# Filler matmuls on the tensor engine to keep its clock up from the last attention rounds into the first expert tile

A Trainium2 kernel in raw Bass, reviewed for correctness before it was run.

## The reference

~~~python
import numpy as np
import jax
import jax.numpy as jnp
def _softmax(x, axis=-1):
    return jax.nn.softmax(x, axis=axis)
def _gelu(x):
    return jax.nn.gelu(x, approximate=True)
def _silu(x):
    return jax.nn.silu(x)
def _sigmoid(x):
    return jax.nn.sigmoid(x)
def _layernorm(x, axis=-1, eps=1e-05):
    m = jnp.mean(x, axis=axis, keepdims=True)
    v = jnp.var(x, axis=axis, keepdims=True)
    return (x - m) / jnp.sqrt(v + eps)
def _scatter_add(tgt, idx, src, axis=0):
    return tgt.at[idx].add(src)
def _segment_sum(src, seg, n):
    return jax.ops.segment_sum(src, seg, n)
kernel_name = 'mk_xattn_ffn_d1_seqx_r4_db2129'
def setup_inputs(seed: int=0):
    np.random.seed(seed)
    _w = jnp.asarray
    def _rec_inputs():
        import jax
        import jax.numpy as jnp
        _rk = jax.random.key(seed)
        x = -0.0005207 + 1.001 * jax.random.normal(jax.random.fold_in(_rk, 1), (16, 256, 256), jnp.float32)
        _lenS = 256 - jax.random.randint(jax.random.fold_in(_rk, 7), (16,), 0, max(1, 256 // 4) + 1, jnp.int32)
        _lenS2 = 77 - jax.random.randint(jax.random.fold_in(_rk, 8), (16,), 0, max(1, 77 // 4) + 1, jnp.int32)
        _ctx_1024P = jax.random.normal(jax.random.fold_in(_rk, 11), (16, 16, 256), jnp.float32)
        _ctx_1024c = jax.random.dirichlet(jax.random.fold_in(_rk, 511), 0.3 * jnp.ones((16,), jnp.float32), (16, 77))
        _ctx_1024t = jnp.einsum('bsk,bkd->bsd', _ctx_1024c, _ctx_1024P)
        _ctx_1024t = _ctx_1024t * jax.lax.rsqrt(jnp.mean(jnp.square(_ctx_1024t)) + 1e-12) * 0.953939
        ctx_1024 = 4.13588e-05 + 0.999923 * (_ctx_1024t + 0.3 * jax.random.normal(jax.random.fold_in(_rk, 611), (16, 77, 256), jnp.float32))
        return (x, ctx_1024)
    x, ctx_1024 = _rec_inputs()
    def _L0_xattn_setup():
        import jax, jax.numpy as jnp
        import numpy as np
        WIDTH = 256
        DATA_WIDTH = 256
        HEADS = 16
        INIT_SCALE = 0.02
        key = jax.random.key(seed)
        ks = jax.random.split(key, 8)
        x = jax.random.normal(ks[0], (2, 256, WIDTH), dtype=jnp.float32)
        data = jax.random.normal(ks[1], (2, 1024, DATA_WIDTH), dtype=jnp.float32)
        Wq = jax.random.normal(ks[2], (WIDTH, WIDTH), dtype=jnp.float32) * INIT_SCALE
        bq = jnp.zeros((WIDTH,), dtype=jnp.float32)
        Wkv = jax.random.normal(ks[3], (DATA_WIDTH, 2 * WIDTH), dtype=jnp.float32) * INIT_SCALE
        bkv = jnp.zeros((2 * WIDTH,), dtype=jnp.float32)
        Wp = jax.random.normal(ks[4], (WIDTH, WIDTH), dtype=jnp.float32) * INIT_SCALE
        bp = jnp.zeros((WIDTH,), dtype=jnp.float32)
        return {'x': x, 'data': data, 'Wq': Wq, 'bq': bq, 'Wkv': Wkv, 'bkv': bkv, 'Wp': Wp, 'bp': bp}
    _L0_xattn_all = _L0_xattn_setup()
    _L0_xattn_in = {k: v for k, v in _L0_xattn_all.items() if k in ('Wq', 'bq', 'Wkv', 'bkv', 'Wp', 'bp')}
    del _L0_xattn_all
    def _L0_ffn_setup():
        import jax, jax.numpy as jnp
        import numpy as np
        D, H, E, K = (256, 1024, 8, 2)
        B, T = (2, 512)
        def _layernorm(x, g, b, eps=1e-05):
            mu = jnp.mean(x, axis=-1, keepdims=True)
            var = jnp.mean(jnp.square(x - mu), axis=-1, keepdims=True)
            return (x - mu) * jax.lax.rsqrt(var + eps) * g + b
        def _expert(x, g, b, W1, b1, W2, b2, Wo, bo):
            x = _layernorm(x, g, b)
            x1 = x @ W1 + b1
            x2 = jnp.clip(x @ W2 + b2, -20.0, 20.0)
            hidden = jnp.clip(x1 * (x2 * jax.nn.sigmoid(x2)), -10000.0, 10000.0)
            return jnp.clip(hidden @ Wo + bo, -10000.0, 10000.0)
        key = jax.random.key(seed)
        ks = jax.random.split(key, 6)
        s = 0.02
        return {'x': jax.random.normal(ks[0], (B, T, D), jnp.float32), 'ln_g': jnp.ones((D,), jnp.float32), 'ln_b': jnp.zeros((D,), jnp.float32), 'router_w': jax.random.normal(ks[1], (D, E), jnp.float32) * s, 'eg': jnp.ones((E, D), jnp.float32), 'eb': jnp.zeros((E, D), jnp.float32), 'W1': jax.random.normal(ks[2], (E, D, H), jnp.float32) * s, 'b1': jnp.zeros((E, H), jnp.float32), 'W2': jax.random.normal(ks[3], (E, D, H), jnp.float32) * s, 'b2': jnp.zeros((E, H), jnp.float32), 'Wo': jax.random.normal(ks[4], (E, H, D), jnp.float32) * s, 'bo': jnp.zeros((E, D), jnp.float32)}
    _L0_ffn_all = _L0_ffn_setup()
    _L0_ffn_in = {k: v for k, v in _L0_ffn_all.items() if k in ('ln_g', 'ln_b', 'router_w', 'eg', 'eb', 'W1', 'b1', 'W2', 'b2', 'Wo', 'bo')}
    del _L0_ffn_all
    return {'x': x, 'ctx_1024': ctx_1024, 'L0_xattn_Wq': _L0_xattn_in['Wq'], 'L0_xattn_bq': _L0_xattn_in['bq'], 'L0_xattn_Wkv': _L0_xattn_in['Wkv'], 'L0_xattn_bkv': _L0_xattn_in['bkv'], 'L0_xattn_Wp': _L0_xattn_in['Wp'], 'L0_xattn_bp': _L0_xattn_in['bp'], 'L0_ffn_ln_g': _L0_ffn_in['ln_g'], 'L0_ffn_ln_b': _L0_ffn_in['ln_b'], 'L0_ffn_router_w': _L0_ffn_in['router_w'], 'L0_ffn_eg': _L0_ffn_in['eg'], 'L0_ffn_eb': _L0_ffn_in['eb'], 'L0_ffn_W1': _L0_ffn_in['W1'], 'L0_ffn_b1': _L0_ffn_in['b1'], 'L0_ffn_W2': _L0_ffn_in['W2'], 'L0_ffn_b2': _L0_ffn_in['b2'], 'L0_ffn_Wo': _L0_ffn_in['Wo'], 'L0_ffn_bo': _L0_ffn_in['bo']}
def reference(x, ctx_1024, L0_xattn_Wq, L0_xattn_bq, L0_xattn_Wkv, L0_xattn_bkv, L0_xattn_Wp, L0_xattn_bp, L0_ffn_ln_g, L0_ffn_ln_b, L0_ffn_router_w, L0_ffn_eg, L0_ffn_eb, L0_ffn_W1, L0_ffn_b1, L0_ffn_W2, L0_ffn_b2, L0_ffn_Wo, L0_ffn_bo):
    import jax
    import jax.numpy as jnp
    def _L0_xattn_ref(x, data, Wq, bq, Wkv, bkv, Wp, bp):
        import jax, jax.numpy as jnp
        import numpy as np
        WIDTH = 256
        DATA_WIDTH = 256
        HEADS = 16
        INIT_SCALE = 0.02
        bs, n_ctx, _ = x.shape
        _, n_data, _ = data.shape
        d = WIDTH // HEADS
        q = (x @ Wq + bq).reshape(bs, n_ctx, HEADS, d)
        kv = (data @ Wkv + bkv).reshape(bs, n_data, HEADS, 2 * d)
        k, v = (kv[..., :d], kv[..., d:])
        scale = 1.0 / np.sqrt(d).astype(np.float32)
        scores = jnp.einsum('bqhd,bkhd->bhqk', q, k) * scale
        attn = jax.nn.softmax(scores, axis=-1)
        out = jnp.einsum('bhqk,bkhd->bqhd', attn, v).reshape(bs, n_ctx, WIDTH)
        return out @ Wp + bp
    def _L0_ffn_ref(x, ln_g, ln_b, router_w, eg, eb, W1, b1, W2, b2, Wo, bo):
        import jax, jax.numpy as jnp
        import numpy as np
        D, H, E, K = (256, 1024, 8, 2)
        B, T = (2, 512)
        def _layernorm(x, g, b, eps=1e-05):
            mu = jnp.mean(x, axis=-1, keepdims=True)
            var = jnp.mean(jnp.square(x - mu), axis=-1, keepdims=True)
            return (x - mu) * jax.lax.rsqrt(var + eps) * g + b
        def _expert(x, g, b, W1, b1, W2, b2, Wo, bo):
            x = _layernorm(x, g, b)
            x1 = x @ W1 + b1
            x2 = jnp.clip(x @ W2 + b2, -20.0, 20.0)
            hidden = jnp.clip(x1 * (x2 * jax.nn.sigmoid(x2)), -10000.0, 10000.0)
            return jnp.clip(hidden @ Wo + bo, -10000.0, 10000.0)
        Bb, Tt, Dd = x.shape
        xf = _layernorm(x.reshape(-1, Dd), ln_g, ln_b)
        N = xf.shape[0]
        logits = xf @ router_w
        scores, idx = jax.lax.top_k(logits, K)
        gate = jax.nn.softmax(scores, axis=-1)
        gates_e = jnp.zeros((N, E), xf.dtype).at[jnp.arange(N)[:, None], idx].add(gate)
        def body(acc, p):
            gcol, g, b, w1, bb1, w2, bb2, wo, bbo = p
            return (acc + gcol[:, None] * _expert(xf, g, b, w1, bb1, w2, bb2, wo, bbo), None)
        out, _ = jax.lax.scan(body, jnp.zeros_like(xf), (gates_e.T, eg, eb, W1, b1, W2, b2, Wo, bo))
        return out.reshape(Bb, Tt, Dd)
    x = x + _L0_xattn_ref(_layernorm(x, axis=-1), ctx_1024, L0_xattn_Wq, L0_xattn_bq, L0_xattn_Wkv, L0_xattn_bkv, L0_xattn_Wp, L0_xattn_bp)
    x = x + _L0_ffn_ref(_layernorm(x, axis=-1), L0_ffn_ln_g, L0_ffn_ln_b, L0_ffn_router_w, L0_ffn_eg, L0_ffn_eb, L0_ffn_W1, L0_ffn_b1, L0_ffn_W2, L0_ffn_b2, L0_ffn_Wo, L0_ffn_bo)
    return x
_drawn_inputs = setup_inputs
def setup_inputs(seed=0):
    import zlib
    import numpy as np
    out = dict(_drawn_inputs(seed))
    spreads = {'L0_xattn_bq': (0.0, 2.0),
     'L0_xattn_bkv': (0.0, 0.1),
     'L0_xattn_bp': (0.0, 0.1),
     'L0_ffn_ln_g': (1.0, 0.2),
     'L0_ffn_ln_b': (0.0, 0.327),
     'L0_ffn_eg': (1.0, 0.6),
     'L0_ffn_eb': (0.0, 0.8),
     'L0_ffn_b1': (0.0, 0.8),
     'L0_ffn_b2': (0.0, 0.8),
     'L0_ffn_bo': (0.0, 0.1)}
    factors = {'L0_xattn_Wq': 8.0}
    for name, (base, spread) in spreads.items():
        noise = np.random.default_rng([zlib.crc32(name.encode()), seed]).standard_normal(out[name].shape)
        drawn = base * np.exp(spread * noise) if base else spread * noise
        out[name] = jnp.asarray(drawn.astype(out[name].dtype))
    for name, factor in factors.items():
        out[name] = (out[name] * factor).astype(out[name].dtype)
    return out
~~~

## The kernel before

This version passed the check below.

Parts that the change does not touch are left out, as marked.

~~~python
from contextlib import ExitStack
import numpy as np
import concourse.bass as bass
from concourse import mybir
from concourse.alu_op_type import AluOpType as ALU
F32 = mybir.dt.float32
F32R = mybir.dt.float32r
BF16 = mybir.dt.bfloat16
I32 = mybir.dt.int32
U32 = mybir.dt.uint32
ACTF = mybir.ActivationFunctionType
AXX = mybir.AxisListType.X
P = 128
BATCH, SEQ, D = 16, 256, 256
CTX = 77
HEADS, HD = 16, 16
EXPERTS, HIDDEN = 8, 1024
EPS = 1e-5
CLIP_OUT = 10000.0
CLIP_GATE = 20.0
TOKENS = BATCH * SEQ
NT = TOKENS // P
PAIRS = NT // 2
DC = D // P
HC = HIDDEN // P
HPC = HEADS // DC
HPB = HPC // 2
HALF = HPB * HD
KEYS = HEADS * CTX
KB = -(-KEYS // P)
TAIL = KEYS - (KB - 1) * P
BLOCK_HEADS = 3
VW = HD + 1
WIDTH = 512
ROW_HALF = 256
Z_TOKEN, Z_G1, Z_G2, Z_FIRST, ZW = D, D + 1, D + 2, D + 3, D + 4
CAP = TOKENS + ROW_HALF
ROWS = TOKENS + ROW_HALF
EARLY_TILES = 20
N_EARLY = -(-(2 * P * EARLY_TILES - EXPERTS * (WIDTH - 1)) // WIDTH)
N_QUARTER = 4
MIN_QUARTERS = 2 * TOKENS // P
MAX_QUARTERS = (2 * TOKENS + EXPERTS * (P - 1)) // P
N_FULL = ((MIN_QUARTERS - N_QUARTER) // 2 - EXPERTS) // 2
MIN_HALF = (MIN_QUARTERS - N_QUARTER) // 2 - 2 * N_FULL
MAX_HALF = (MAX_QUARTERS + EXPERTS - 2 * N_QUARTER) // 2 - 2 * N_FULL
N_LATE = N_FULL - N_EARLY
TYPES = ("F" * (N_FULL - MIN_HALF) + "FH" * (MIN_HALF - N_QUARTER - 1) + "FHQ" * N_QUARTER + "FH"
         + "H" * (MAX_HALF - MIN_HALF))
MAX_TILES = len(TYPES)
MIN_TILES = N_FULL + MIN_HALF + N_QUARTER
LAG = 4
HR = 4
UNITS = [8 if t == "F" else 4 for t in TYPES]
CHUNKS = [1 if t == "F" else 2 for t in TYPES]
SUBS = [{"F": 4, "H": 2, "Q": 1}[t] for t in TYPES]
XBANKS = [2 if t == "F" else 1 for t in TYPES]
SPLIT = [j for j, t in enumerate(TYPES) if t != "Q"]
WHOLE = [j for j, t in enumerate(TYPES) if t == "Q"]
# ... lines 60 to 63 left out
THIRD_ORDER = [j for i in SPLIT
# ... lines 65 to 71 left out
UNIT_OF = [(j, u) for j in range(MAX_TILES) for u in range(UNITS[j])]
SPLIT_AT = {"HQF": {0: [(1, 1, 0)], 1: [(1, 1, 1)], 2: [(1, 0, 0)]},
# ... lines 74 to 80 left out
FIRST_PIECES = {EARLY_TILES + 8: [(1, 0)], EARLY_TILES + 9: [(1, 1)],
# ... lines 82 to 86 left out
def rows_at(j):
    return (3, 4, 6, 7) if j == 0 else (3, 4, 5, 6) if TYPES[j] == "F" else (0, 1, 2, 3)
def splits(j, u, more=True):
    kinds = (TYPES[j:] + "H")[0:2]
    if kinds == "HQ":
# ... lines 92 to 102 left out
PIECE = {tiles: split_order(tiles) for tiles in range(MIN_TILES, MAX_TILES + 1)}
def pieces_done(j, w, c=1, more=True):
    return PIECE[MAX_TILES if more else j + 1][j, w, c] + 1
NTHR_E, NTHR_H, NTHR_P = 2 * P * EARLY_TILES // WIDTH, TOKENS // ROW_HALF, TOKENS // WIDTH
C_IDENT = 0
C_TRI = C_IDENT + P
C_IOTA = C_TRI + P
C_VMASK = C_IOTA + P
C_TOKEN = C_VMASK + KB * BLOCK_HEADS
C_THR_E = C_TOKEN + NT
C_THR_H = C_THR_E + NTHR_E
C_THR_P = C_THR_H + NTHR_H
C_BASE = C_THR_P + NTHR_P
C_OFF = C_BASE + EXPERTS
C_ADD = C_OFF + 2 * EXPERTS
C_SIGN = C_ADD + 3
C_END = C_SIGN + 6
X_G, X_B, X_B1, X_B2, X_E = 0, DC, 2 * DC, 2 * DC + HC, 2 * DC + 2 * HC
X_END = X_E + 1
# ... lines 122 to 149 left out
XR, XFR = 10, 4
PR, ZR = 4, 5
MV = 4
SCALE = 1.0 / float(np.sqrt(HD))
FIRST_ROUND, OVERLAP = -5, NT
LAST_ROUND = NT + 8
LATE_GATES = PAIRS - 3
SCORES_OF_BATCH = 8
# ... lines 158 to 179 left out
def build(nc, a, out):
    with ExitStack() as ctx:
        scope = [ctx]
        def sb(name, shape, dt=F32):
            return scope[-1].enter_context(nc.sbuf_tensor(name, shape, dt))
        def sem(name):
            return ctx.enter_context(nc.semaphore(name))
        def sems(name, n):
            return [sem(f"{name}{i}") for i in range(n)]
        z_rows = nc.dram_tensor("z_rows", [EXPERTS * CAP, ZW], F32, kind="Internal").ap()
        v_flat = nc.dram_tensor("v_flat", [BATCH, KEYS, VW], F32, kind="Internal").ap()
# ... lines 191 to 236 left out
        banks = [ctx.enter_context(nc.psum_tensor(f"bank{i}", [P, 512], F32)) for i in range(8)]
# ... lines 238 to 325 left out
        tri = sb("tri", [P, P], BF16)
        ones = sb("ones", [P, P], BF16)
        off = sb("off", [P, 2, EXPERTS], BF16)
        both = sb("both", [P, NT, EXPERTS], BF16)
# ... lines 330 to 343 left out
        whole = [sb(f"whole{i}", [P, 2, HIDDEN]) for i in range(2)]
        score_bank, trans_bank, value_bank, misc_bank = (
            banks[0:3], banks[3:5], banks[5], banks[6:8])
        gate_bank, up_bank, down_bank = (banks[0], banks[3]), (banks[1], banks[4]), banks[5:7]
# ... lines 348 to 374 left out
        def tiles_from(e, tile, count, body, ending):
            if tile + 1 == MAX_TILES:
                body(tile, False)
                ending(tile + 1)
            elif tile + 1 < MIN_TILES:
                body(tile, True)
                tiles_from(e, tile + 1, count, body, ending)
            else:
                with e.If(count < tile + 2):
                    body(tile, False)
                    ending(tile + 1)
                with e.Else():
                    body(tile, True)
                    tiles_from(e, tile + 1, count, body, ending)
        def sync_program(e):
# ... lines 390 to 547 left out
            def write_pads():
                e.wait_ge(pads_known, 1)
                for x in range(EXPERTS):
# ... lines 551 to 554 left out
                    if x == EXPERTS // 2:
                        load_matrix(2, 2)
            def tile(j, more=True):
                if TYPES[j] == "Q" and j == WHOLE[0]:
                    e.wait_ge(quarter_known, 1)
# ... lines 560 to 592 left out
        def pool_program(e):
# ... lines 594 to 651 left out
            def put_rows(p):
# ... lines 653 to 656 left out
                for t in range(2):
                    for k in range(2):
                        e.indirect_dma_start(
                            out=z_rows, out_offset=bass.IndirectOffsetOnAxis(
                                ap=slot[:, 2 * p + t, k:k + 1], axis=0),
                            in_=z[p % ZR][:, t, :], in_offset=None,
                            bounds_check=EXPERTS * CAP - 1, oob_is_err=True).then_inc(
                                f_put[p % ZR], 16)
            for i in range(2):
# ... lines 666 to 698 left out
            def scatter(j):
# ... lines 700 to 704 left out
                for s in range(SUBS[j]):
# ... lines 706 to 708 left out
                    e.indirect_dma_start(
                        out=out, out_offset=bass.IndirectOffsetOnAxis(
                            ap=token[j % 4][:, s:s + 1], axis=0),
                        in_=yo[j % 2][:, s, :], in_offset=None, bounds_check=ROWS - 1,
                        oob_is_err=True, compute_op=ALU.add).then_inc(f_scatter, 16)
            for i in range(FIRST_ROUND, LAST_ROUND + 1):
                if 0 <= i - 3 < NT:
# ... lines 716 to 729 left out
            for p in range(LATE_GATES, PAIRS):
                put_rows(p)
            def tile(j, more=True):
                if more:
                    keep(j + 1)
# ... lines 735 to 744 left out
        def act_program(e):
# ... lines 746 to 1004 left out
            def late(n, last):
                if 0 <= n - 2 < last:
                    high_hidden(n - 2)
                if 0 <= n - 1 < last:
                    silu_gate(n - 1)
            def tile(j, more=True):
                _, at_scale, at_high, _ = rows_at(j)
                for u in range(UNITS[j]):
# ... lines 1013 to 1047 left out
        def dve_program(e):
# ... lines 1049 to 1114 left out
            def normalized(i):
                view = value_bank[:, 0:HEADS * VW].rearrange("p (h d) -> p h d", h=HEADS)
                e.wait_ge(values_mm, i + 1)
                e.reciprocal(recip[i % 2][:, :].unsqueeze(2), view[:, :, HD:VW]).then_inc(
# ... lines 1119 to 1303 left out
            e.tensor_copy(tri[:, :], const[:, C_TRI:C_TRI + P])
            e.memset(ones[:, :], 1.0)
            e.tensor_copy(off[:, :, :], const[:, C_OFF:C_OFF + 2 * EXPERTS].rearrange(
                "p (t x) -> p t x", t=2))
# ... lines 1308 to 1311 left out
            def round_ops(i):
# ... lines 1313 to 1363 left out
                if i == EARLY_TILES + 6:
                    early_counts()
            def low_weights(j, w, c, more=True):
                e.wait_ge(w_high, pieces_done(j, w, c, more))
                if j == 1 and w == 1 and c == 0:
# ... lines 1369 to 1422 left out
                                    ALU.add).then_inc(y_added, 1)
                for s in range(n // 2):
                    e.tensor_tensor(
                        yo[j % 2][:, 2 * s:2 * s + 2, :],
                        down_bank[s][:, :].rearrange("p (s d) -> p s d", d=D),
                        bo_row[j % PR][:, :].unsqueeze(1).broadcast_to([P, 2, D]),
                        ALU.add).then_inc(y_added, 1)
            def clip_out(j):
                y_j = yo[j % 2][:, 0:SUBS[j], :]
                e.wait_ge(y_added, YBANK0[j + 1])
                e.tensor_scalar(y_j, y_j, CLIP_OUT, -CLIP_OUT, ALU.min, ALU.max).then_inc(
                    y_clipped, 1)
            for i in range(FIRST_ROUND, OVERLAP):
                round_ops(i)
            def late(n, last):
                if 0 <= n - 2 < last and TYPES[UNIT_OF[n - 2][0]] != "Q":
                    low_hidden(n - 2)
                if 0 <= n - 1 < last:
                    gated(n - 1)
            def tile(j, more=True):
                at_low = rows_at(j)[3]
                for u in range(UNITS[j]):
                    n = UNIT0[j] + u
                    if more and u == at_low:
                        low_rows(j + 1)
                    if u:
                        for piece in splits(j, u - 1, more):
                            low_weights(*piece, more)
                    elif j:
                        for piece in splits(j - 1, UNITS[j - 1] - 1):
                            low_weights(*piece)
                    late(n, UNIT0[j + 1])
                    clip_gate(n)
                    if u == LAG - 1 and j:
                        finish_tile(j - 1)
                    if outputs_after(j, u) is not None:
                        clip_out(outputs_after(j, u))
                    if j == 0:
                        round_ops(OVERLAP + u)
                        if u == UNITS[0] - 1:
                            count_halves()
                    if j == 1 and u == 0:
                        full_table()
                    if j == 1 and u == 2:
                        half_table()
                    if j == 2 and u == 2:
                        quarter_table()
            def ending(tiles):
                j = tiles - 1
                clip_out(j - 1)
                late(UNIT0[tiles], UNIT0[tiles])
                late(UNIT0[tiles] + 1, UNIT0[tiles])
                e.wait_ge(f_scatter, 16 * SUB0[j - 1])
                for s in range(SUBS[j]):
                    rows = yo[j % 2][:, s, :]
                    e.wait_ge(last_mm, s + 1)
                    e.tensor_tensor(rows, last_bank(j, s)[:, 0:D], bo_row[j % PR][:, :],
                                    ALU.add).then_inc(last_added, 1)
                    e.wait_ge(last_added, s + 1)
                    e.tensor_scalar(rows, rows, CLIP_OUT, -CLIP_OUT, ALU.min, ALU.max).then_inc(
                        last_clipped, 1)
            for j in range(2):
                tile(j)
            count = e.value_load(tile_count[0:1, 0:1], min_val=MIN_TILES, max_val=MAX_TILES)
            tiles_from(e, 2, count, tile, ending)
        def pe_program(e):
            def claim(name, i):
                bank, before = misc[name, i]
                if before:
                    e.wait_ge(*misc_read[before[0]](before[1]))
                return misc_bank[bank]
            def scores(i, m):
                b, s = divmod(i, 2)
                if s == 0 and m == 0:
                    e.wait_ge(q_low, b + 1)
                    e.wait_ge(f_kblocks[b % 2], 16 * HPC * (b // 2 + 1))
                u0 = 4 * i + 2 * m
                if u0 >= 2:
                    e.wait_ge(less_max, u0 - 1)
                for k, (qs, w) in enumerate(((q_h, 0), (q_l, 0), (q_h, 1))):
                    for g in range(2):
                        mm = e.matmul(
                            score_bank[(u0 + g) % 3][:, 0:HPB * CTX],
                            qs[b % 2][g * HALF:(g + 1) * HALF, m, s * P:(s + 1) * P],
                            k_blocks[b % 2][g * HALF:(g + 1) * HALF, w, m, :, :].rearrange(
                                "p h k -> p (h k)"), start=(k == 0), stop=(k == 2))
                        if k == 2:
                            mm.then_inc(scores_mm, 1)
            def transpose_probs(i, g):
                v = 3 * i + g
                ps = trans_bank[v % 2]
                flat = probs[i % 2][:, :, :].rearrange("p h k -> p (h k)")
                if g == 0:
                    e.wait_ge(exp_made, 2 * i + 2)
                if v >= 2:
                    e.wait_ge(probs_t_out, v - 1)
                for j, k in enumerate(range(4 * g, min(4 * g + 4, KB))):
                    size = P if k < KB - 1 else TAIL
                    mm = e.transpose(ps[0:size, j * P:(j + 1) * P], flat[:, k * P:k * P + size],
                                     ident)
                mm.then_inc(probs_t_mm, 1)
            def transpose_ctx(b):
                ps = claim("ctx", b)
                e.wait_ge(f_ctx[b % 2], 16 * (b // 2 + 1))
                for c in range(DC):
                    mm = e.transpose(ps[:, c * CTX:(c + 1) * CTX],
                                     cs[b % 2][:, c * P:(c + 1) * P], ident[0:CTX, 0:CTX])
                mm.then_inc(ctx_t_mm, 1)
            def transpose_attn(i):
                ps = claim("attn", i)
                e.wait_ge(attn_made, i + 1)
                for c in range(DC):
                    mm = e.transpose(ps[:, c * P:(c + 1) * P], attn[i % 2][:, c * P:(c + 1) * P],
                                     ident)
                mm.then_inc(attn_t_mm, 1)
            def queries(b):
                ps = claim("q", b)
                e.wait_ge(xn_t_out, 2 * b + 2)
                if b == 0:
                    e.wait_ge(f_wq, 16)
                for m in range(DC):
                    for c in range(DC):
                        mm = e.matmul(ps[:, m * SEQ:(m + 1) * SEQ], wq[:, c, m * P:(m + 1) * P],
                                      xn_t[b % 2][:, c, :], start=(c == 0), stop=(c == DC - 1))
                mm.then_inc(q_mm, 1)
            def project(i):
                ps = claim("proj", i)
                e.wait_ge(attn_t_out, i + 1)
                if i == 0:
                    e.wait_ge(f_wp, 32)
                for c in range(DC):
                    mm = e.matmul(ps[:, 0:D], attn_t[i % 2][:, c, :], wp[:, c, :], start=(c == 0),
                                  stop=(c == DC - 1))
                mm.then_inc(proj_mm, 1)
            def transpose_xn(i):
                ps = claim("xn", i)
                e.wait_ge(xn_made, i + 1)
                for c in range(DC):
                    mm = e.transpose(ps[:, c * P:(c + 1) * P], xn[i % 2][:, c * P:(c + 1) * P],
                                     ident)
                mm.then_inc(xn_t_mm, 1)
            def values(i):
                b = i // 2
                if i:
                    e.wait_ge(attn_made, i)
                if i % 2 == 0:
                    e.wait_ge(v_spread, 6 * (b + 1))
                for k in range(KB):
                    if k % 4 == 0:
                        e.wait_ge(probs_t_out, 3 * i + k // 4 + 1)
                    first, nh = block_heads(k)
                    size = P if k < KB - 1 else TAIL
                    mm = e.matmul(
                        value_bank[:, first * VW:(first + nh) * VW], probs_t[i % 2][0:size, k, :],
                        v_blocks[b % 2][0:size, k, 0:nh, :].rearrange("p j d -> p (j d)"),
                        start=(k == 0), stop=(k == KB - 1), skip_group_check=True)
                mm.then_inc(values_mm, 1)
            def route_logits(i):
                ps = claim("logits", i)
                e.wait_ge(xf_t_out, i + 1)
                if i == 0:
                    e.wait_ge(f_router, 16)
                for c in range(DC):
                    mm = e.matmul(ps[:, 0:EXPERTS], xf_t[i % 2][:, c, :], router[:, c, :],
                                  start=(c == 0), stop=(c == DC - 1))
                mm.then_inc(logits_mm, 1)
            def keys_values(b):
                ps = claim("k", b)
                e.wait_ge(ctx_t_out, b + 1)
                if b == 0:
                    e.wait_ge(f_kv, 32)
                for m in range(DC):
                    for c in range(DC):
                        mm = e.matmul(ps[:, m * CTX:(m + 1) * CTX], wk[:, c, m * P:(m + 1) * P],
                                      c_t[:, c, :], start=(c == 0), stop=(c == DC - 1))
                mm.then_inc(k_mm, 1)
                ps = claim("v", b)
                for c in range(DC):
                    mm = e.matmul(ps[0:CTX, 0:D], c_t[:, c, :], wv[:, c, :], start=(c == 0),
                                  stop=(c == DC - 1))
                mm.then_inc(v_mm, 1)
            def transpose_xf(i):
                ps = claim("xf", i)
                e.wait_ge(xf_made, i + 1)
                for c in range(DC):
                    mm = e.transpose(ps[:, c * P:(c + 1) * P], xf[i % XFR][:, c * P:(c + 1) * P],
                                     ident)
                mm.then_inc(xf_t_mm, 1)
            def place_pair(p):
                ps = claim("place", p)
                n = 2 * EXPERTS
                e.wait_ge(cum_made, 2 * p + 2)
                e.matmul(ps[:, 0:n], tri[:, :],
                         both[:, 2 * p:2 * p + 2, :].rearrange("p t x -> p (t x)"), start=True,
                         stop=False, skip_group_check=True)
                e.matmul(ps[:, 0:n], ones[:, :], off[:, :, :].rearrange("p t x -> p (t x)"),
                         start=False, stop=False, skip_group_check=True)
                e.matmul(ps[:, 0:n + EXPERTS], ones[:, :],
                         cum[:, 2 * p:2 * p + 3, :].rearrange("p t x -> p (t x)"), start=False,
                         stop=True, skip_group_check=True).then_inc(place_mm, 1)
            def behind_scores(i):
                return 0 <= i + 1 < NT - 1
            def transpose_rows_of_blocks(i):
                if 0 <= i + 3 < NT:
                    transpose_xn(i + 3)
                if 0 <= i - 4 < NT:
                    transpose_xf(i - 4)
            def round_first(i):
                even, nb = i % 2 == 0, i // 2 + 1
                batch = 0 <= nb < BATCH
                if 0 <= i < NT:
                    scores(i, 0)
                if behind_scores(i - 1):
                    transpose_rows_of_blocks(i - 1)
                if 0 <= i - 1 < NT:
                    transpose_probs(i - 1, 0)
                if 0 <= i - 2 < NT:
                    transpose_attn(i - 2)
                if 0 <= i - 1 < NT:
                    transpose_probs(i - 1, 1)
                if batch and even:
                    keys_values(nb)
                if batch and not even:
                    queries(nb)
            def round_second(i):
                if 0 <= i < NT:
                    scores(i, 1)
                if 0 <= i - 1 < NT:
                    transpose_probs(i - 1, 2)
                if 0 <= i - 5 < NT:
                    route_logits(i - 5)
                if 0 <= i - 2 < NT:
                    project(i - 2)
                if i % 2 == 0 and 0 <= i // 2 - 4 < PAIRS:
                    place_pair(i // 2 - 4)
                if 0 <= i - 1 < NT:
                    values(i - 1)
            def round_third(i):
                if i % 2 and 0 <= i // 2 + 2 < BATCH:
                    transpose_ctx(i // 2 + 2)
                if not behind_scores(i):
                    transpose_rows_of_blocks(i)
                if i == NT - 2:
                    transpose_rows(0, (0, 1))
            def transpose_rows(j, cols):
                e.wait_ge(f_zg[j % 2], 16 * (j // 2 + 1))
                for c in cols:
                    if j == 0:
                        claim("rows", c)
                    elif j == 1:
                        e.wait_ge(less_max, 4 * NT)
                        e.wait_ge(rows_scaled, 2 + c)
                    else:
                        e.wait_ge(place_read, PAIRS)
                        e.wait_ge(rows_scaled, 2 * j)
                    for s in range(SUBS[j]):
                        at = (s if TYPES[j] == "F" else c * SUBS[j] + s) * P
                        bank = row_bank(j, c if TYPES[j] == "F" else 0)
                        mm = e.transpose(bank[:, at:at + P], zg[j % 2][:, s, c * P:(c + 1) * P],
                                         ident)
                    if TYPES[j] == "F" or c == DC - 1:
                        mm.then_inc(rows_t_mm, 1)
            def up(n, w, ps, free, done):
                j, u = UNIT_OF[n]
                cols = WIDTH if TYPES[j] == "F" else ROW_HALF
                if n == 0:
                    e.wait_ge(less_max, 4 * NT)
                if n == 1:
                    e.wait_ge(probs_t_out, 3 * NT)
                if u == 0 and TYPES[j] == "Q":
                    e.wait_ge(f_whole[w], 16 * (WHOLE.index(j) + 1))
                    e.wait_ge(rows_high, j + 1)
                elif u == 0:
                    e.wait_ge(w_low, pieces_done(j, w))
                    e.wait_ge(rows_low, split_before(j) + 1)
                if n >= 2:
                    e.wait_ge(free, n - 1)
                for h in range(CHUNKS[j] if TYPES[j] == "Q" else 0):
                    m = 2 * u + h
                    for c in range(DC):
                        mm = e.matmul(
                            ps[:, h * P:(h + 1) * P], whole[w][:, c, m * P:(m + 1) * P],
                            xq[:, c, :], start=(h == 0 and c == 0),
                            stop=(c == DC - 1), skip_group_check=True)
                for h in range(CHUNKS[j] if TYPES[j] != "Q" else 0):
                    m = u if TYPES[j] == "F" else 2 * u + h
                    for c in range(DC):
                        for k, (ws, xx) in enumerate(((wh, xh), (wh, xl), (wl, xh))):
                            mm = e.matmul(
                                ps[:, h * cols:(h + 1) * cols],
                                ws[split_before(j) % 2][:, w, c, m * P:(m + 1) * P],
                                xx[j % 2][:, c, 0:cols],
                                start=(h == 0 and c == 0 and k == 0),
                                stop=(c == DC - 1 and k == 2), skip_group_check=True)
                mm.then_inc(done, 1)
            def up_gate(n):
                up(n, 1, gate_bank[n % 2], gate_out, gate_mm)
            def up_value(n):
                up(n, 0, up_bank[n % 2], hid_made, up_mm)
            def down(n, more=True):
                j, u = UNIT_OF[n]
                q = split_before(j) % 2
                if u == 0:
                    if j:
                        e.wait_ge(y_added, YBANK0[j])
                    else:
                        e.wait_ge(attn_made, NT)
                        e.wait_ge(*misc_read[last_on_bank6[0]](last_on_bank6[1]))
                    if TYPES[j] == "Q":
                        e.wait_ge(f_raw[2], 16 * (THIRD_ORDER.index(j) + 1))
                    else:
                        e.wait_ge(w_low, pieces_done(j, 2, 1, more))
                chunks = CHUNKS[j]
                if TYPES[j] == "Q":
                    e.wait_ge(hid_high, n + 1)
                    for h in range(chunks):
                        m = chunks * u + h
                        mm = e.matmul(
                            down_bank[0][:, 0:D], hq[n % (HR - 1)][:, h * P:(h + 1) * P],
                            raw[2][:, m // 4, (m % 4) * D:(m % 4 + 1) * D], start=(m == 0),
                            stop=(m == HC - 1), skip_group_check=True)
                else:
                    e.wait_ge(hid_low, hid_split(n))
                for h in range(chunks if TYPES[j] != "Q" else 0):
                    m = chunks * u + h
                    for s in range(SUBS[j]):
                        at = (h * SUBS[j] + s) * P
                        high, low = hh[n % HR], hl[n % (HR - 1)]
                        for k, (hs, ws) in enumerate(((high, wh), (high, wl), (low, wh))):
                            mm = e.matmul(
                                down_bank[s // 2][:, (s % 2) * D:(s % 2 + 1) * D],
                                hs[:, at:at + P],
                                ws[q][:, 2, m // 4, (m % 4) * D:(m % 4 + 1) * D],
                                start=(m == 0 and k == 0 and s % 2 == 0),
                                stop=(m == HC - 1 and k == 2), skip_group_check=True)
                mm.then_inc(down_mm, 1)
            def last_down(j, u):
                n, q = UNIT0[j] + u, split_before(j) % 2
                if u == 0:
                    e.wait_ge(w_low, pieces_done(j, 2, 1, False))
                e.wait_ge(hid_low, hid_split(n))
                for s in range(SUBS[j]):
                    if u == 0:
                        e.wait_ge(y_added, last_bank_free(j, s))
                    for h in range(CHUNKS[j]):
                        m, at = CHUNKS[j] * u + h, (h * SUBS[j] + s) * P
                        high, low = hh[n % HR], hl[n % (HR - 1)]
                        for k, (hs, ws) in enumerate(((high, wh), (high, wl), (low, wh))):
                            mm = e.matmul(
                                last_bank(j, s)[:, 0:D], hs[:, at:at + P],
                                ws[q][:, 2, m // 4, (m % 4) * D:(m % 4 + 1) * D],
                                start=(m == 0 and k == 0), stop=(m == HC - 1 and k == 2))
                    if u == LAG - 1:
                        mm.then_inc(last_mm, 1)
                    elif s == SUBS[j] - 1:
                        mm.then_inc(down_mm, 1)
            e.wait_ge(f_const, 32)
            e.wait_ge(setup_ready, 1)
            for i in range(FIRST_ROUND, OVERLAP):
                round_first(i)
                round_second(i)
                round_third(i)
            for n in range(UNITS[0]):
                up_gate(n)
                round_first(OVERLAP + n)
                up_value(n)
                round_second(OVERLAP + n)
                if n >= LAG:
                    down(n - LAG)
                round_third(OVERLAP + n)
                for c in range(DC):
                    if n == rows_at(0)[0] + c:
                        transpose_rows(1, (c,))
            def tile(j, more=True):
                for u in range(UNITS[j]):
                    n = UNIT0[j] + u
                    if u or j > 1:
                        behind_up(n - 1, more or u == 0)
                    up_gate(n)
                    up_value(n)
            def behind_up(n, more):
                j, u = UNIT_OF[n]
                down(n - LAG, more or u < LAG)
                if u == rows_at(j)[0] and more:
                    transpose_rows(j + 1, (0, 1))
            def ending(tiles):
                behind_up(UNIT0[tiles] - 1, False)
                for u in range(LAG):
                    last_down(tiles - 1, u)
            tile(1)
            e.wait_ge(half_known, 1)
            count = e.value_load(tile_count[0:1, 0:1], min_val=MIN_TILES, max_val=MAX_TILES)
            tiles_from(e, 2, count, tile, ending)
        block = ctx.enter_context(nc.Block())
        block.sync(sync_program)
        block.gpsimd(pool_program)
        block.scalar(act_program)
        block.vector(dve_program)
        block.tensor(pe_program)
def kernel(**inputs):
    import concourse.bacc as bacc
    from concourse.bass_utils import run_bass_kernel_spmd
    def columns(v):
        v = np.asarray(v)
        return v.reshape(-1, P).T
    def get(name):
        return np.asarray(inputs[name])
    wkv = get("L0_xattn_Wkv").reshape(D, HEADS, 2, HD)
    bkv = get("L0_xattn_bkv").reshape(HEADS, 2, HD)
    par = np.stack([np.concatenate([columns(get(n)[e]) for n in
                                    ("L0_ffn_eg", "L0_ffn_eb", "L0_ffn_b1", "L0_ffn_b2")]
                                   + [np.full((P, 1), e, np.float32)], axis=1)
                    for e in range(EXPERTS)])
    arrays = {
        "x": get("x").reshape(TOKENS, D),
        "ctx": get("ctx_1024").reshape(BATCH * CTX, D),
        "wq": get("L0_xattn_Wq"),
        "wk": wkv[:, :, 0, :].reshape(D, D),
        "wv": wkv[:, :, 1, :].reshape(D, D),
        "wp": get("L0_xattn_Wp"),
        "qk_bias": np.concatenate([columns(get("L0_xattn_bq")),
                                   columns(bkv[:, 0, :].reshape(D))], axis=1),
        "bv": bkv[:, 1, :].reshape(1, D),
        "bp": get("L0_xattn_bp").reshape(1, D),
        "ln_g": get("L0_ffn_ln_g").reshape(1, D),
        "ln_b": get("L0_ffn_ln_b").reshape(1, D),
        "router": get("L0_ffn_router_w"),
        "W1": get("L0_ffn_W1"),
        "W2": get("L0_ffn_W2"),
        "Wo": get("L0_ffn_Wo"),
        "par": par,
        "bo": get("L0_ffn_bo"),
        "const": constants(),
        "pad": pad_rows(),
    }
    nc = bacc.Bacc("TRN2", target_bir_lowering=False, num_devices=1)
    feed, aps = {}, {}
    for name, v in arrays.items():
        v = np.ascontiguousarray(v)
        feed[f"in_{name}"] = v
        aps[name] = nc.dram_tensor(f"in_{name}", v.shape, mybir.dt.from_np(v.dtype),
                                   kind="ExternalInput").ap()
    out = nc.dram_tensor("out_rows", [ROWS, D], F32, kind="ExternalOutput").ap()
    build(nc, aps, out)
    r = run_bass_kernel_spmd(nc, [feed], core_ids=[0])
    return r.results[0]["out_rows"][0:TOKENS].reshape(BATCH, SEQ, D)
~~~

## The change

The tensor engine has idle gaps in the last four attention rounds, while it waits for the vector and scalar engines, so it may enter the expert phase at the throttled clock. The change adds `stay_busy(n)`, which issues `n` matmuls of `ones` by `ones` whose results nobody reads. They go to columns 384 to 511 of `value_bank`, beyond the 272 columns that the attention values use, with `start=False` so that the values' accumulation state is left alone. Bursts of 12, 12 and 8 run in rounds `NT - 4` to `NT - 1`, and 12 more run before the first `up_gate`.

~~~diff
--- before.py
+++ after.py
@@ -1619,8 +1619,12 @@
                          start=False, stop=False, skip_group_check=True)
                 e.matmul(ps[:, 0:n + EXPERTS], ones[:, :],
                          cum[:, 2 * p:2 * p + 3, :].rearrange("p t x -> p (t x)"), start=False,
                          stop=True, skip_group_check=True).then_inc(place_mm, 1)
+            def stay_busy(n):
+                for _ in range(n):
+                    e.matmul(value_bank[:, 2 * D - P:2 * D], ones[:, :], ones[:, :], start=False,
+                             stop=True, skip_group_check=True)
             def behind_scores(i):
                 return 0 <= i + 1 < NT - 1
             def transpose_rows_of_blocks(i):
                 if 0 <= i + 3 < NT:
@@ -1633,8 +1637,10 @@
                 if 0 <= i < NT:
                     scores(i, 0)
                 if behind_scores(i - 1):
                     transpose_rows_of_blocks(i - 1)
+                if NT - 4 <= i < NT:
+                    stay_busy(12)
                 if 0 <= i - 1 < NT:
                     transpose_probs(i - 1, 0)
                 if 0 <= i - 2 < NT:
                     transpose_attn(i - 2)
@@ -1644,14 +1650,18 @@
                     keys_values(nb)
                 if batch and not even:
                     queries(nb)
             def round_second(i):
+                if NT - 4 <= i < NT:
+                    stay_busy(12)
                 if 0 <= i < NT:
                     scores(i, 1)
                 if 0 <= i - 1 < NT:
                     transpose_probs(i - 1, 2)
                 if 0 <= i - 5 < NT:
                     route_logits(i - 5)
+                if NT - 4 <= i < NT:
+                    stay_busy(8)
                 if 0 <= i - 2 < NT:
                     project(i - 2)
                 if i % 2 == 0 and 0 <= i // 2 - 4 < PAIRS:
                     place_pair(i // 2 - 4)
@@ -1781,8 +1791,9 @@
             for i in range(FIRST_ROUND, OVERLAP):
                 round_first(i)
                 round_second(i)
                 round_third(i)
+            stay_busy(12)
             for n in range(UNITS[0]):
                 up_gate(n)
                 round_first(OVERLAP + n)
                 up_value(n)
~~~

## The check

The check is the build for the chip, then a run in the instruction-level simulator with its race detector on. The run must end, and the outputs must be finite and agree with the reference within bounds. The ways it can end:

A. it passes
B. a data race: two accesses to the same memory (SBUF, PSUM or DRAM) that nothing orders, a PSUM bank conflict among them
C. a semaphore race: a wait that different increments can meet, or an increment or clear that is not ordered with a wait and can change what the wait sees
D. deadlock or hang: instructions wait on each other for ever, whether the build finds the cycle, the simulator stops, or the run times out
E. NaN or inf turns up in an output or on the way
F. wrong values: finite, but they differ from the reference by more than the check allows
G. a read of memory that was never written or still holds another tile's data, or an access out of bounds
H. the build refuses the kernel: no space, an operand or instruction that the hardware rules do not allow, or a check of the builder such as low-precision accumulation
I. the chip stops the program with an error

## The review, before the run

**Data and accumulation bits.** `values` fills `HEADS * VW` = 16 × 17 = 272 columns, and the filler writes 384:512, so no bytes overlap. Each `values(i)` is one unbroken run on PE, so no filler falls inside an open group. Its `start=(k == 0)` clears the written-bits of the whole bank. The first filler therefore overwrites and later ones add 128 each, which stays finite. The first burst is in round 28, long after `values` first ran, so nothing unwritten is accumulated. Safe.

**Operands.** `ones` is bf16 [128, 128], and the output is 128 fp32 columns inside one bank. `place_pair` already reads `ones` behind `cum_made` from round 8, so the memset is ordered before round 28. Shapes and dtypes are legal, and `skip_group_check=True` is the form `place_pair` uses. Safe.

**Expert phase.** `down_bank[0]` is also bank 5. `down` starts at `n >= LAG`, later on the same engine, and its first matmul has `start=True`. The second half of the bank (256:512) is then overwritten, so no filler sum reaches `yo`. Rounds `OVERLAP + n` are at least `NT`, so the guarded bursts do not repeat there. Safe.

**Semaphores.** The filler neither waits nor increments, so no counts move and no new cycle can form.

**Bank 5 against VectorE.** This place deserves the least trust. `normalized(i)` waits for `values_mm` and reads `value_bank` on DVE. Before the change the only PE writer in this phase was `values`, guarded by `e.wait_ge(attn_made, i)`. `stay_busy` has no such guard. The Trainium skill's PSUM page says that two engines on one bank and quadrant collide even at disjoint columns. The filler covers all four quadrants of the bank that DVE reads.

Each burst, against the last `values` issued before it:

- Round i, second burst (12) and third burst (8): both follow `transpose_attn(i - 2)`, which waits `attn_made >= i - 1`. `normalized(i-2)` has finished and `values(i-1)` is still to come. Safe.
- Round i, first burst (12): it comes before `transpose_attn(i - 2)`. `values(i-2)` ended round i-1, so DVE may be reading the bank now. The PE waits in between are `less_max >= 4i - 1` in `scores(i, 0)` and those of `transpose_rows_of_blocks`. With i = 28, `values(26)` has signalled `values_mm = 27`. PE has waited for `less_max >= 111`, `xn_made >= 31` and `xf_made >= 24`, but not for `attn_made >= 27`.
- The burst of 12 after the loop: `values(30)` ran in round 31. Only `transpose_xf(27)` follows, with its bank claim and `xf_made >= 28`. The wait `attn_made >= 31` first appears in `round_first(NT)`, after this burst and `up_gate(0)`.

**Could another wait supply the order?** `less_max >= 4i - 1` covers only three of the four score groups of round i-1, and `values(i-2)` comes after that round's last scores. A DVE order with the score work first leaves `normalized` behind it. `xf_made` would help only if DVE normalises the newer block before the xf block three older is finished. `round_ops` is not shown, so this cannot be ruled out. PE takes the xf transpose before `transpose_attn`, which suggests that xf is ready earlier. The misc-bank claims concern banks 6 and 7, whose users on PE mostly come before `values`.

Choosing spare columns and `start=False` also suggests that the burst was expected to run while the attention values were still live, which is when DVE reads them. Values would come out right in a model that ignores banks, but a detector that counts bank conflicts should report PE's write against DVE's `reciprocal` or the multiply after it.

Chances: A 22%, B 71%, C 1%, D 1%, E 1%, F 1%, G 1%, H 1%, I 1%.

Forecast: B

## The result

The version failed with a data race.

~~~text
PsumBankConflict: PSUM bank conflict (core 0): DVE READ(bank5) and the earlier PE WRITE(bank5) both use PSUM bank 5, partitions 0-31, and nothing orders them: the earlier instruction is PE instruction #1366 and engine DVE is only synchronized with PE instructions through #1342. Two engines may not access one 2048-byte PSUM bank within the same 32-partition quadrant at the same time, reads included and whether or not their bytes overlap (here partitions 0-127 on PE and 0-127 on DVE): the bank is one single-ported RAM per partition and the hardware does not arbitrate. On trn2 the NEFF runs to completion and NRT reports TRAINIUM_NC_ERROR_TYPE_PSUM_COLLISION (NRT_EXEC_COMPLETED_WITH_ERR, code 1004), a colliding read can return corrupted data and a colliding Activation or DVE write is mostly dropped; measured for every pairing of a PE write, an Activation read or write and a DVE read or write in one block, clean across quadrants and across banks. Order the two with a semaphore wait, or put them on different banks. (neuron-cc's scheduler fences such pairs, in a pass concourse does not run; Tile serializes the accesses to each PSUM bank.)
Prior Instruction I-14772 :  PE Matmult out=[dt.float32@bank5_set+384:[[512, 128], [1, 128]]] in=[dt.bfloat16@ones_set:[[128, 128], [1, 128]], dt.bfloat16@ones_set:[[128, 128], [1, 128]]] start_tensor_calc=False stop_tensor_calc=True tile_size=(128, 128) tile_position=(0, 0) 
Current Instruction I-9717 : DVE Reciprocal wait:S[values_mm]>=27 out=[dt.float32@recip0_set:[[16, 128], [1, 16]]] in=[dt.float32@bank5_set+16:[[512, 128], [17, 16]]]  update:S[recip_made]++1
~~~

## The repair

A later version passed the same check. Against the failing version:

~~~diff
--- before.py
+++ after.py
@@ -1614,59 +1614,58 @@
                 e.wait_ge(cum_made, 2 * p + 2)
                 e.matmul(ps[:, 0:n], tri[:, :],
                          both[:, 2 * p:2 * p + 2, :].rearrange("p t x -> p (t x)"), start=True,
                          stop=False, skip_group_check=True)
                 e.matmul(ps[:, 0:n], ones[:, :], off[:, :, :].rearrange("p t x -> p (t x)"),
                          start=False, stop=False, skip_group_check=True)
                 e.matmul(ps[:, 0:n + EXPERTS], ones[:, :],
                          cum[:, 2 * p:2 * p + 3, :].rearrange("p t x -> p (t x)"), start=False,
                          stop=True, skip_group_check=True).then_inc(place_mm, 1)
-            def stay_busy(n):
+            def stay_busy(n, bank):
                 for _ in range(n):
-                    e.matmul(value_bank[:, 2 * D - P:2 * D], ones[:, :], ones[:, :], start=False,
-                             stop=True, skip_group_check=True)
+                    e.matmul(bank[:, 0:P], ones[:, :], ones[:, :], start=True, stop=True)
             def behind_scores(i):
                 return 0 <= i + 1 < NT - 1
             def transpose_rows_of_blocks(i):
                 if 0 <= i + 3 < NT:
                     transpose_xn(i + 3)
                 if 0 <= i - 4 < NT:
                     transpose_xf(i - 4)
             def round_first(i):
                 even, nb = i % 2 == 0, i // 2 + 1
                 batch = 0 <= nb < BATCH
                 if 0 <= i < NT:
                     scores(i, 0)
                 if behind_scores(i - 1):
                     transpose_rows_of_blocks(i - 1)
                 if NT - 4 <= i < NT:
-                    stay_busy(12)
+                    e.wait_ge(probs_t_out, 3 * i - 4)
+                    stay_busy(14, trans_bank[(3 * i - 3) % 2])
                 if 0 <= i - 1 < NT:
                     transpose_probs(i - 1, 0)
                 if 0 <= i - 2 < NT:
                     transpose_attn(i - 2)
                 if 0 <= i - 1 < NT:
                     transpose_probs(i - 1, 1)
                 if batch and even:
                     keys_values(nb)
                 if batch and not even:
                     queries(nb)
             def round_second(i):
                 if NT - 4 <= i < NT:
-                    stay_busy(12)
+                    e.wait_ge(less_max, 4 * i)
+                    stay_busy(14, score_bank[(4 * i + 2) % 3])
                 if 0 <= i < NT:
                     scores(i, 1)
                 if 0 <= i - 1 < NT:
                     transpose_probs(i - 1, 2)
                 if 0 <= i - 5 < NT:
                     route_logits(i - 5)
-                if NT - 4 <= i < NT:
-                    stay_busy(8)
                 if 0 <= i - 2 < NT:
                     project(i - 2)
                 if i % 2 == 0 and 0 <= i // 2 - 4 < PAIRS:
                     place_pair(i // 2 - 4)
                 if 0 <= i - 1 < NT:
                     values(i - 1)
             def round_third(i):
                 if i % 2 and 0 <= i // 2 + 2 < BATCH:
                     transpose_ctx(i // 2 + 2)
@@ -1786,19 +1785,20 @@
                         mm.then_inc(last_mm, 1)
                     elif s == SUBS[j] - 1:
                         mm.then_inc(down_mm, 1)
             e.wait_ge(f_const, 32)
             e.wait_ge(setup_ready, 1)
             for i in range(FIRST_ROUND, OVERLAP):
                 round_first(i)
                 round_second(i)
                 round_third(i)
-            stay_busy(12)
+            e.wait_ge(less_max, 4 * NT - 2)
+            stay_busy(14, score_bank[(4 * NT - 3) % 3])
             for n in range(UNITS[0]):
                 up_gate(n)
                 round_first(OVERLAP + n)
                 up_value(n)
                 round_second(OVERLAP + n)
                 if n >= LAG:
                     down(n - LAG)
                 round_third(OVERLAP + n)
                 for c in range(DC):
~~~

## Which parts matter

Each of these was run through the same check:

- only the part of the repair at lines 1662 to 1663 (from `if NT - 4 <= i < NT:`) of the failing version: failed with a data race, as before

## Why

**The fault.** `value_bank` is `banks[5]`. `stay_busy` writes `value_bank[:, 2 * D - P:2 * D]`, columns 384 to 511, on all 128 partitions. In `normalized(i)`, DVE reads the same bank after `e.wait_ge(values_mm, i + 1)`. The bytes are disjoint, because the values end at column 271. The rule, however, goes by bank and 32-partition quadrant, and both accesses cover all four quadrants.

The message names a `Reciprocal` with `wait:S[values_mm]>=27`. That is `normalized(26)`; its output `recip0` fits 26 % 2 = 0. `values(26)` is issued in round 27, by `values(i - 1)`. PE then issues:

- 2 transposes of `transpose_ctx(15)` in round 27's `round_third`;
- 6 matmuls of `scores(28, 0)`;
- 2 transposes each of `transpose_xn(30)` and `transpose_xf(23)`;
- the 12 fillers of round 28's first burst (28 is `NT - 4`).

That makes 24 instructions. If #1342 is the last matmul of `values(26)`, the one that increments `values_mm`, then #1366 is the twelfth filler. The two numbers in the message differ by exactly 24.

DVE's wait orders it after `values(26)` only. In the other direction, the PE wait that would cover the reads is `attn_made >= 27`, in `transpose_attn(26)`, and it stands after the burst. So nothing orders the fillers and the reciprocal.

**The other bursts.** The second and third bursts of a round follow `transpose_attn(i - 2)`, which waits `attn_made >= i - 1`. They also precede `values(i - 1)` on PE, and the next DVE reader waits for that. They are ordered on both sides.

The burst of 12 after the loop follows `values(30)` with no wait on `attn_made` in between, so it may have the same fault. That depends on where `round_ops`, which is not shown, places `normalized(30)`: if that comes after `clip_gate(0)`, and `clip_gate(0)` waits for `up_gate(0)`, the burst is ordered before the read. The run stopped before reaching it.

**The repair.** `stay_busy` takes a bank, and each remaining burst gets a bank that PE already owns at that point.

- First burst: `trans_bank[(3 * i - 3) % 2]` behind `probs_t_out >= 3 * i - 4`. With v = 3(i - 1), these are the bank and the wait that `transpose_probs(i - 1, 0)` uses right afterwards. Its four full blocks then overwrite the scrap.
- Second burst: `score_bank[(4 * i + 2) % 3]` behind `less_max >= 4 * i`. The bank's last user was score group 4i - 1, which that count covers. `scores(i, 1)` then overwrites it with `start=True`.
- After the loop: group 125 was the last on `score_bank[2]`, and `less_max >= 4 * NT - 2` = 126 covers it.

The repair cures the fault. The fillers leave bank 5, and each wait shows that the new bank has been read out. By the code, the changes to the first burst remove the reported conflict, those to the burst after the loop remove any like conflict there, and the second burst's move was not needed for this fault (none of these was run alone).

Deleting the burst of 8 (lines 1662 to 1663) was run alone and failed with a data race as before, so the fault does not depend on that burst. Going from 12 to 14 and dropping `skip_group_check` play no part in the conflict. Nor does `start=True`, since the message concerns bank access and not accumulation.

**Not settled.** The new waits were not tried without the new banks, nor the reverse. Whether the burst after the loop races was not run alone. Moving the first burst below `transpose_attn(i - 2)` would also order it by the code (not run). A wait on `attn_made` before the last burst would order that one, but it could deadlock if DVE reaches `normalized(30)` after a wait for `up_gate(0)`; `round_ops` and `clip_gate` are not shown. No timing is shown, so the benefit to the clock is open.

## On a chip

It can do harm: the Trainium skill's PSUM page reports that a TensorE write and a VectorE read on one bank and quadrant, at disjoint columns too, raise `PSUM_COLLISION` (status 1004), and that colliding reads mostly return wrong data, here the softmax sums or attention values. Whether the two overlap in time on a given run is not shown.

## The review in hindsight

The review was right. The deciding step was to place each burst against the nearest wait on `attn_made`: "it comes before `transpose_attn(i - 2)`", worked out for i = 28 with `values_mm = 27`, the very trip and wait in the message. It also kept apart the bursts that are ordered, and the run that only deleted the burst of 8 agrees with that.

One small flaw is real. It lists the PE waits between `values(i-2)` and the first burst as `scores` and `transpose_rows_of_blocks` only. For i = 28, `transpose_ctx(15)` in round 27's `round_third` also lies in between, with a bank claim and a wait on `f_ctx`; for i = 31, `transpose_rows(0, (0, 1))` does. Only the general remark on misc-bank claims touches these, and its "mostly" leaves a gap. Walking `round_third` as well, and naming the `q_low` and `f_kblocks` waits of `scores(28, 0)`, would have completed the list, and the walk gives the 24 instructions of the message.

## What to carry to other kernels

When dummy or extra matmuls are added to a PSUM bank, ask who else touches that bank, not which columns are free: another engine's read of disjoint columns in the same bank and quadrant still conflicts when nothing orders the two. For each place of insertion, find the last PE write that released the reader and the PE wait that shows the reader has finished; work issued between the two is unordered unless some other wait, on either engine, orders it. A place to consider for scrap work is a bank that PE is about to overwrite, behind a wait that proves its last contents were read out; check the bank's other users, its accumulation state and that the wait can be met there.
